# A change to a kernel

A Trainium2 kernel in Tile for eight cores. Each change is traced through the code before it is run; then its result is given, and at the end why.

## The inputs

From the reference program:

~~~python
kernel_name = 'mk_prb_d1_jaxref_r8_9901a1'
~~~

The reference program's inputs, by name, type and shape, before any split over the cores:

~~~text
L0_attn_x: bfloat16 [2, 512, 256]
L0_attn_Wq: bfloat16 [256, 256]
L0_attn_Wk: bfloat16 [256, 64]
L0_attn_Wv: bfloat16 [256, 64]
L0_attn_Wo: bfloat16 [256, 256]
L0_ffn_SU_ug: bfloat16 [256]
L0_ffn_SU_dp: bfloat16 [1024]
L0_ffn_Wscale_ug: bfloat16 [2048]
L0_ffn_Wscale_dp: bfloat16 [256]
L0_ffn_W_up: bfloat16 [1024, 256]
L0_ffn_W_gate: bfloat16 [1024, 256]
L0_ffn_W_down: bfloat16 [256, 1024]
~~~

## The kernel

This version passes the check below. Lines that stand in the diff are not repeated here, as marked.

~~~python
# ... lines 1 to 3 stand in the diff
from concourse.libnrt import PhysicalAddress, get_dma_mask_from_physical, logical_to_physical_core_id
BF = mybir.dt.bfloat16
F32 = mybir.dt.float32
ALU = mybir.AluOpType
ACTF = mybir.ActivationFunctionType
AX = mybir.AxisListType
GROUPS = [list(range(8))]
def input_shard_spec():
    g = ("core_b", "hbm")
    return {
        "L0_attn_x": ("core_a", None, None),
        "L0_ffn_W_up": (g, None),
        "L0_ffn_W_gate": (g, None),
        "L0_ffn_SU_dp": (g,),
    }
def _const_tables():
    bf = ml_dtypes.bfloat16
    p = np.arange(128)
    ident = np.eye(128, dtype=np.float32)
    had = np.array([[(-1.0) ** bin(a & b).count("1") for b in p] for a in p], dtype=np.float32)
# ... lines 24 to 39 stand in the diff
    return es
def kernel(tc, ins, outs):
    nc = tc.nc
    out = outs[0]
# ... lines 44 to 306 stand in the diff
                me = arm.pa.phys
                dst = logical_to_physical_core_id(base, arm.node_id_4)
                pa = PhysicalAddress.from_phys(dst, node_id=arm.node_id_4)
                es = _mask(me, dst, 16)
                mask = sum(1 << e for e in es[:8])
                cc.remote_dma_fused([bass.RemoteDMATransfer(dma_engine_mask=mask, srcs=[fin[:]],
                                     dsts=[bass.Dst(gath[:, rank, :], rid=pa.rid, pnc=pa.pnc, write_sem=s_out.sem)])])
                if rank == 0:
                    cc.wait_inc(s_out, 64, acquire=[gath[:]])
        ov = out[:, :, :].rearrange("b (p i) d -> p b (i d)", i=4)
        nc.sync.dma_start(out=ov, in_=gath[:].rearrange("p (b i) d -> p b (i d)", b=2))
~~~

## The check

Each version is built for the chip and then run in the instruction-level simulator with its race detector on. The run must end, and the outputs must be finite and agree with the reference within bounds. A version can fail by a data race, a semaphore race, a deadlock, NaN or inf, wrong values, a read of memory that it has not written, or a refusal by the build. The simulator fills memory that was never written with NaN and refuses most reads of bytes that still belong to an earlier tile. Tile gives a tile its slot at its first write; tiles of one tag take their slots in the order in which the code first writes them, while other ready work may be reordered; a deadlock over slots is found when the kernel is built.

## Change 1, to the kernel above

~~~diff
--- before.py
+++ after.py
@@ -1,3 +1,4 @@
+from contextlib import ExitStack
 import numpy as np
 import ml_dtypes
 from concourse import bass, mybir
@@ -24,16 +25,35 @@
     sel = np.zeros((128, 4, 32), np.float32)
     for q in p:
         sel[q, :, q % 32] = 1.0
-    common = np.concatenate([ident, had, -had, sel.reshape(128, 128)], axis=1).astype(bf)
-    own = np.zeros((4, 128, 136), np.float32)
+    aug = np.zeros((128, 8), np.float32)
+    aug[:, 0] = p % 32 == 16
+    common = np.concatenate([ident, aug, had, -had, sel.reshape(128, 128)], axis=1).astype(bf)
+    own = np.zeros((4, 128, 640), np.float32)
     h4 = np.array([[(-1.0) ** bin(a & b).count("1") for b in range(4)] for a in range(4)])
     for i in range(4):
         key = (4 * np.arange(32)[None, :] + np.arange(4)[:, None]).reshape(-1)
         tok = 4 * (p % 32) + i
         own[i, :, 0:128] = np.where(key[None, :] > tok[:, None], -1e30, 0.0)
-        own[i, :, 128:132] = h4[i][None, :]
-        own[i, :, 132] = (p % 32 == 16).astype(np.float32)
+        for a in range(4):
+            own[i, :, 128 + 128 * a:256 + 128 * a] = h4[i, a] * ident
     return common, own.astype(bf)
+ORDER = """
+xe1:A xe0:D wtr0:P svT:D xq0:D we0:D xq1:D K0:P K1:P diag0:D Q0:P Q1:P we1:A fold1:P qT3:D kT:A diag1:D suh:G
+A3:P qTr:D m3_1:D svb:P m3_0:D svT2:A A20_2:P wF1:A fold0:P wF0:A dT0:P p3lo:P dT1:P m20_3:D dTe:A m20_2:D
+g1:P g0:P q3lo:D A20_0:P B3_0:P sgh:G th1:A m3_2:D m3_3:D sc1:G sc2:G th0:A h1_1:D e3_1:A e3_0:A u1:P us1:A
+V:P m20_0:D p20hi:P u0:P us0:A gwm:P m20_1:D vaug:A q20hi:D h1_0:D p20lo:P q20lo:D p3hi:P gwe:A B20_2:P
+e20_3:A A1_2:P q3hi:D e20_2:A B20_0:P h_0:D m1_2:D h_1:D B3_2:P e3_2:A A1_0:P e20_0:A dn0:P m1_3:D m1_1:D
+dn1:P e3_3:A m1_0:D p1:P q1:D pe0:A pv20_0:P pv20_3:P pv20_2:P B1:P e20_1:A e1_2:A pv3_0:P pv3_3:P pe1:D
+pv3_1:P pv3_2:P pv20_1:P e1_0:A f20a:D pv1_2:P pv1_0:P e1_1:A send:G e1_3:A pv1_1:P f3a:D pv1_3:P f1a:D
+f20b:P f3b:P f20c:D FX:P f1b:P f3c:D f1c:D FR:P FW:P fin:D
+"""
+BANKS = """
+a1_0:2 a1_1:6 a1_2:6 a1_3:1 a20_0:2 a20_1:0 a20_2:1 a20_3:7 a3_0:0 a3_1:4 a3_2:3 a3_3:5 b1_0:2 b1_1:7 b1_2:6
+b1_3:1 b20_0:5 b20_1:3 b20_2:0 b20_3:2 b3_0:7 b3_1:4 b3_2:4 b3_3:7 dp:2 fp0:6 fp1:2 gp:7 kp:0 n1:2 n20hi:4
+n20lo:5 n3hi:4 n3lo:0 op:1 pg0:1 pg1:6 po0:0 po1:4 pu0:3 pu1:5 pv1:6 pv20:5 pv3:0 qp:1 svp:3 svp2:6 tp1:6
+tp20:5 tp3:0 tw0:4 tw1:2 tx0:0 tx1:1 vp:6
+"""
+NWARM = 9
 def _mask(src, dst, n, skip=0):
     free = get_dma_mask_from_physical(src, dst)
     es = [e for e in range(16) if free >> e & 1]
@@ -44,263 +64,444 @@
     common_np, own_np = _const_tables()
     common_d = nc.inline_tensor(common_np, name="ctab")
     own_d = nc.inline_tensor(own_np, name="otab")
-    pid_sp = nc.sync.partition_id()
-    i_sp = pid_sp & 3
-    pid_pe = nc.tensor.partition_id()
-    i_pe = pid_pe & 3
+    ET = mybir.EngineType
     x_d = ins["L0_attn_x"]
     with (
         tc.sbuf_pool(name="const", bufs=1) as cp,
         tc.sbuf_pool(name="work", bufs=1) as wp,
         tc.sbuf_pool(name="rot", bufs=3) as rp,
-        tc.psum_pool(name="ps", bufs=8) as pp,
+        ExitStack() as stack,
+        tc.manual_schedule(),
     ):
-        def ps(dt=F32):
-            n = 512 if dt == F32 else 1024
-            return pp.tile([128, n], dt, name="ps", tag="ps")
+        order = [e.split(":") for e in ORDER.split()]
+        bank_of = {k: int(v) for k, v in (e.split(":") for e in BANKS.split())}
+        pools = [stack.enter_context(tc.psum_pool(name=f"pb{b}", bufs=1)) for b in range(8)]
+        tiles = {}
+        def T(name, dt=F32):
+            if name not in tiles:
+                b = bank_of[name]
+                tiles[name] = pools[b].tile([128, 512 if dt == F32 else 1024], dt, name=f"pb{b}", tag=f"pb{b}")
+            return tiles[name]
         x_sb = cp.tile([128, 4, 256], BF, name="x_sb")
         xv = x_d[0].rearrange("(p i) d -> p i d", i=4)
+        common = cp.tile([128, 520], BF, name="common")
+        wk_sb = cp.tile([128, 2, 64], BF, name="wk_sb")
+        wq_sb = cp.tile([128, 2, 256], BF, name="wq_sb")
+        own = cp.tile([128, 640], BF, name="own")
+        wv_sb = cp.tile([128, 2, 64], BF, name="wv_sb")
+        up_sb = cp.tile([128, 2, 256], BF, name="up_sb")
+        ga_sb = cp.tile([128, 2, 256], BF, name="ga_sb")
+        sva = cp.tile([6, 128], BF, name="sva")
+        svb = cp.tile([4, 128], BF, name="svb")
+        wd_sb = cp.tile([128, 2, 1024], BF, name="wd_sb")
+        wo_sb = cp.tile([64, 4, 256], BF, name="wo_sb")
+        x_own = cp.tile([128, 256], BF, name="x_own")
+        std = wp.tile([128, 4], F32, name="std")
+        eps = wp.tile([128, 1], F32, name="eps")
+        dmy = wp.tile([128, 8], F32, name="dmy")
+        fill = wp.tile([128, 512], BF, name="fill")
+        wkp = cp.tile([128, 2, 4, 32], BF, name="wkp")
+        wqp = cp.tile([128, 2, 4, 4, 32], BF, name="wqp")
+        nmz = wp.tile([128, 4, 4, 32], BF, name="nmz")
+        vaug = wp.tile([128, 4, 4, 17], BF, name="vaug")
+        gath = wp.tile([128, 8, 256], BF, name="gath")
+        def kxm(w):
+            return w[:, :].rearrange("(c p) n -> p c n", p=128)
         nc.sync.dma_start(out=x_sb[:, 0:2, :], in_=xv[:, 0:2, :])
-        common = cp.tile([128, 512], BF, name="common")
         nc.scalar.dma_start(out=x_sb[:, 2:4, :], in_=xv[:, 2:4, :])
-        nc.scalar.dma_start(out=common[:], in_=common_d[:, :])
-        ident = common[:, 0:128]
-        had = common[:, 128:256]
-        nhad = common[:, 256:384]
-        sel = common[:, 384:512]
-        wk_sb = cp.tile([128, 2, 64], BF, name="wk_sb")
-        nc.sync.dma_start(out=wk_sb[:], in_=ins["L0_attn_Wk"][:, :].rearrange("(c p) n -> p c n", p=128))
-        wq_sb = cp.tile([128, 2, 256], BF, name="wq_sb")
-        nc.sync.dma_start(out=wq_sb[:], in_=ins["L0_attn_Wq"][:, :].rearrange("(c p) n -> p c n", p=128))
-        own = cp.tile([128, 136], BF, name="own")
+        nc.vector.memset(fill[:], 0.0)
+        nc.vector.memset(eps[:], 1e-5)
+        nc.vector.memset(dmy[:], 1.0)
+        nc.scalar.activation(out=dmy[:, 5:6], in_=eps[:], func=ACTF.Sqrt)
+        nc.vector.memset(wkp[:], 0.0)
+        nc.vector.memset(wqp[:], 0.0)
+        nc.vector.memset(nmz[:], 0.0)
+        nc.vector.memset(vaug[:], 1.0)
+        wu = pools[bank_of["tw0"]].tile([128, 512], F32, name="wu", tag=f"pb{bank_of['tw0']}")
+        for k in range(NWARM):
+            nc.tensor.matmul(wu[:], lhsT=fill[:, 0:128], rhs=fill[:], start=True, stop=True)
+        nc.scalar.dma_start(out=common[:, 0:136], in_=common_d[:, 0:136])
+        nc.sync.dma_start(out=wk_sb[:], in_=kxm(ins["L0_attn_Wk"]))
+        nc.scalar.dma_start(out=ga_sb[:], in_=kxm(ins["L0_ffn_W_gate"]))
+        nc.sync.dma_start(out=up_sb[:], in_=kxm(ins["L0_ffn_W_up"]))
+        nc.scalar.dma_start(out=wq_sb[:], in_=kxm(ins["L0_attn_Wq"]))
+        nc.gpsimd.dma_start(out=sva[0:2, :], in_=ins["L0_ffn_SU_ug"][:].rearrange("(c p) -> c p", p=128))
+        nc.gpsimd.dma_start(out=sva[2:4, :], in_=ins["L0_ffn_SU_dp"][:].rearrange("(c p) -> c p", p=128))
+        nc.gpsimd.dma_start(out=sva[4:6, :], in_=ins["L0_ffn_Wscale_dp"][:].rearrange("(c p) -> c p", p=128))
+        nc.gpsimd.memset(gath[:], 0.0)
+        i_ve = nc.vector.partition_id() & 3
+        nc.vector.tensor_copy(out=dmy[:, 4:5], in_=dmy[:, bass.ds(i_ve, 1)])
+        i_sp = nc.sync.partition_id() & 3
         nc.sync.dma_start(out=own[:], in_=own_d[bass.ds(i_sp, 1), :, :].rearrange("o p n -> p (o n)"))
-        mneg = own[:, 0:128]
-        wv_sb = cp.tile([128, 2, 64], BF, name="wv_sb")
-        nc.sync.dma_start(out=wv_sb[:], in_=ins["L0_attn_Wv"][:, :].rearrange("(c p) n -> p c n", p=128))
-        up_sb = cp.tile([128, 2, 256], BF, name="up_sb")
-        nc.scalar.dma_start(out=up_sb[:], in_=ins["L0_ffn_W_up"][:, :].rearrange("(c p) n -> p c n", p=128))
-        ga_sb = cp.tile([128, 2, 256], BF, name="ga_sb")
-        nc.sync.dma_start(out=ga_sb[:], in_=ins["L0_ffn_W_gate"][:, :].rearrange("(c p) n -> p c n", p=128))
-        sv = cp.tile([10, 128], BF, name="sv")
+        nc.sync.dma_start(out=common[:, 136:520], in_=common_d[:, 136:520])
         wsu = ins["L0_ffn_Wscale_ug"][:].rearrange("(u i c p) -> u i c p", u=2, i=4, c=2)
         for u in range(2):
-            nc.sync.dma_start(out=sv[2 * u:2 * u + 2, :], in_=wsu[u, bass.ds(i_sp, 1), :, :].rearrange("i c p -> (i c) p"))
-        nc.sync.dma_start(out=sv[4:6, :], in_=ins["L0_ffn_SU_ug"][:].rearrange("(c p) -> c p", p=128))
-        nc.sync.dma_start(out=sv[6:8, :], in_=ins["L0_ffn_SU_dp"][:].rearrange("(c p) -> c p", p=128))
-        nc.sync.dma_start(out=sv[8:10, :], in_=ins["L0_ffn_Wscale_dp"][:].rearrange("(c p) -> c p", p=128))
-        wd_sb = cp.tile([128, 2, 1024], BF, name="wd_sb")
-        nc.sync.dma_start(out=wd_sb[:], in_=ins["L0_ffn_W_down"][:, :].rearrange("(c p) n -> p c n", p=128))
-        wo_sb = cp.tile([64, 4, 256], BF, name="wo_sb")
+            nc.sync.dma_start(out=svb[2 * u:2 * u + 2, :], in_=wsu[u, bass.ds(i_sp, 1), :, :].rearrange("i c p -> (i c) p"))
+        nc.sync.dma_start(out=wd_sb[:], in_=kxm(ins["L0_ffn_W_down"]))
+        nc.sync.dma_start(out=wv_sb[:], in_=kxm(ins["L0_attn_Wv"]))
         wov = ins["L0_attn_Wo"][:, :].rearrange("(g h d) e -> g d h e", g=4, h=4)
         for g in range(4):
             nc.sync.dma_start(out=wo_sb[16 * g:16 * g + 16], in_=wov[g])
-        wkp = cp.tile([128, 2, 4, 32], BF, name="wkp")
-        wqp = cp.tile([128, 2, 4, 4, 32], BF, name="wqp")
-        nc.gpsimd.memset(wkp[:], 0.0)
-        nc.gpsimd.memset(wqp[:], 0.0)
-        nmz = wp.tile([128, 4, 4, 32], BF, name="nmz")
-        nc.gpsimd.memset(nmz[:], 0.0)
-        vaug = wp.tile([128, 4, 4, 17], BF, name="vaug")
-        nc.gpsimd.memset(vaug[:], 1.0)
+        nc.sync.dma_start(out=x_own[:], in_=xv[:, bass.ds(i_sp, 1), :].rearrange("p o d -> p (o d)"))
+        ident = common[:, 0:128]
+        aug = common[:, 128:129]
+        had = common[:, 136:264]
+        nhad = common[:, 264:392]
+        sel = common[:, 392:520]
+        mneg = own[:, 0:128]
         xn = wp.tile([128, 4, 256], BF, name="xn")
         mv = wp.tile([128, 4, 2], F32, name="mv")
         rstd = wp.tile([128, 4], F32, name="rstd")
-        std = wp.tile([128, 4], F32, name="std")
-        eps = wp.tile([128, 1], F32, name="eps")
-        nc.gpsimd.memset(eps[:], 1e-5)
-        for t in range(4):
+        def bn(t):
             st = rp.tile([128, 6], F32, name="st")
             nc.vector.bn_stats(out=st[:], in_=x_sb[:, t, :])
+            return st
+        def ag(t, st):
             nc.vector.bn_aggr(out=mv[:, t, :], in_=st[:])
-        for hf in range(2):
+        def sq(hf):
             s = slice(2 * hf, 2 * hf + 2)
             nc.scalar.activation(out=std[:, s], in_=mv[:, s, 1], func=ACTF.Sqrt, bias=eps[:, 0:1])
+        def rc(hf):
+            s = slice(2 * hf, 2 * hf + 2)
             nc.vector.reciprocal(out=rstd[:, s], in_=std[:, s])
-        for t in range(4):
+        xnT = wp.tile([128, 2, 4, 4, 32], BF, name="xnT")
+        tx = [T("tx0", BF), T("tx1", BF)]
+        def nrm(t):
             nc.vector.tensor_scalar(out=xn[:, t, :], in0=x_sb[:, t, :], scalar1=mv[:, t, 0:1], scalar2=rstd[:, t:t + 1],
                                     op0=ALU.subtract, op1=ALU.mult)
+            for c in range(2):
+                nc.tensor.transpose(tx[c][:, t * 128:(t + 1) * 128], xn[:, t, c * 128:(c + 1) * 128], ident)
+        wT = wp.tile([128, 2, 512], BF, name="wT")
+        def wtr(hc):
+            t = T(f"tw{hc}", BF)
+            for u, w in ((1, ga_sb), (0, up_sb)):
+                for c in range(2):
+                    nc.tensor.transpose(t[:, u * 256 + c * 128:u * 256 + (c + 1) * 128], w[:, c, hc * 128:(hc + 1) * 128], ident)
+        s0, s1 = bn(0), bn(1)
+        ag(0, s0)
+        ag(1, s1)
+        sq(0)
+        s2, s3 = bn(2), bn(3)
+        rc(0)
+        ag(2, s2)
+        ag(3, s3)
+        sq(1)
+        nc.tensor.transpose(T("svp", BF)[:, 0:6], sva[:], ident[0:6, 0:6])
+        nrm(0)
+        nrm(1)
+        wtr(1)
+        rc(1)
+        nrm(2)
+        nrm(3)
+        nc.scalar.activation(out=dmy[:, 6:7], in_=std[:, 3:4], func=ACTF.Exp)
         nc.gpsimd.tensor_copy(out=wkp[:, :, :, 0:16], in_=wk_sb[:].rearrange("p c (g d) -> p c g d", g=4))
         for c in range(2):
             nc.gpsimd.tensor_copy(out=wqp[:, c, :, :, 0:16], in_=wq_sb[:, c, :].rearrange("p (g h d) -> p h g d", g=4, h=4))
-        xnT = wp.tile([128, 2, 4, 4, 32], BF, name="xnT")
-        for c in range(2):
-            tp = ps(BF)
-            for t in range(4):
-                nc.tensor.transpose(tp[:, t * 128:(t + 1) * 128], xn[:, t, c * 128:(c + 1) * 128], ident)
-            src = tp[:, 0:512].rearrange("p (i kb q) -> p i kb q", i=4, kb=4)
-            dst = xnT[:, c].rearrange("p kb i q -> p i kb q")
-            if c == 0:
-                nc.vector.tensor_copy(out=dst, in_=src)
-            else:
-                nc.scalar.copy(out=dst, in_=src)
-        own32 = wp.tile([128, 8], F32, name="own32")
-        nc.vector.tensor_copy(out=own32[:], in_=own[:, 128:136])
-        kT = wp.tile([128, 4, 4, 32], BF, name="kT")
-        kp = ps()
-        for c in range(2):
-            nc.tensor.matmul(kp[:], lhsT=wkp[:, c].rearrange("p g d -> p (g d)"), rhs=xnT[:, c].rearrange("p kb i q -> p (kb i q)"),
-                             start=(c == 0), stop=(c == 1))
-        nc.scalar.activation(out=kT[:].rearrange("p kb i q -> p (kb i q)"), in_=kp[:],
-                             func=ACTF.Identity, scale=0.25, bias=own32[:, 4:5])
-        qT = wp.tile([128, 4, 4, 32], BF, name="qT")
-        qp = ps()
-        qv = qp[:].rearrange("p (j h q) -> p j h q", j=4, h=4)
-        first = True
-        for c in range(2):
-            for h in range(4):
-                nc.tensor.matmul(qv[:, :, h, :], lhsT=wqp[:, c, h].rearrange("p g d -> p (g d)"),
-                                 rhs=xnT[:, c, :, bass.ds(i_pe, 1), :].rearrange("p kb o q -> p kb (o q)"),
-                                 start=first, stop=(c == 1), skip_group_check=True)
-                first = False
-        nc.vector.tensor_copy(out=qT[:].rearrange("p j h q -> p (j h q)"), in_=qp[:])
-        vp = ps()
-        for kb in range(4):
-            for c in range(2):
-                nc.tensor.matmul(vp[:, kb * 64:(kb + 1) * 64], lhsT=xnT[:, c, kb].rearrange("p i q -> p (i q)"),
-                                 rhs=wv_sb[:, c, :], start=(c == 0), stop=(c == 1))
-        nc.scalar.copy(out=vaug[:, :, :, 0:16], in_=vp[:, 0:256].rearrange("p (kb g d) -> p kb g d", kb=4, g=4))
-        svp = ps(BF)
-        nc.tensor.transpose(svp[:, 0:10], sv[:], ident[0:10, 0:10])
-        svT = wp.tile([128, 10], F32, name="svT")
-        nc.vector.tensor_copy(out=svT[:], in_=svp[:, 0:10])
+        svT = wp.tile([128, 6], F32, name="svT")
+        svT2 = wp.tile([128, 4], F32, name="svT2")
+        suh = wp.tile([128, 2], F32, name="suh")
         sgh = wp.tile([128, 2], F32, name="sgh")
         sc = wp.tile([128, 2], F32, name="sc")
-        suh = wp.tile([128, 2], F32, name="suh")
-        wss = wp.tile([128, 2, 4], F32, name="wss")
-        nc.gpsimd.tensor_scalar(out=sgh[:], in0=svT[:, 2:4], scalar1=0.5, scalar2=None, op0=ALU.mult)
-        nc.gpsimd.tensor_mul(out=sc[:], in0=sgh[:], in1=svT[:, 0:2])
-        nc.gpsimd.tensor_mul(out=sc[:], in0=sc[:], in1=svT[:, 6:8])
-        nc.gpsimd.tensor_scalar(out=suh[:], in0=svT[:, 4:6], scalar1=1.0 / 16.0, scalar2=None, op0=ALU.mult)
-        for co in range(2):
-            nc.gpsimd.tensor_scalar(out=wss[:, co, :], in0=own32[:, 0:4], scalar1=svT[:, 8 + co:9 + co], scalar2=None, op0=ALU.mult)
-        diag = wp.tile([128, 2, 4, 128], BF, name="diag")
-        for co in range(2):
-            for a in range(4):
-                nc.gpsimd.tensor_scalar(out=diag[:, co, a, :], in0=ident, scalar1=wss[:, co, a:a + 1], scalar2=None, op0=ALU.mult)
-        wT = wp.tile([128, 2, 512], BF, name="wT")
-        for hc in range(2):
-            tp = ps(BF)
-            for u, w in enumerate((up_sb, ga_sb)):
-                for c in range(2):
-                    nc.tensor.transpose(tp[:, u * 256 + c * 128:u * 256 + (c + 1) * 128], w[:, c, hc * 128:(hc + 1) * 128], ident)
-            nc.vector.tensor_copy(out=wT[:, hc, :], in_=tp[:, 0:512])
+        xq = wp.tile([128, 2, 4, 32], BF, name="xq")
+        kT = wp.tile([128, 4, 4, 32], BF, name="kT")
+        qT = wp.tile([128, 4, 4, 32], BF, name="qT")
+        qTf = qT[:].rearrange("p j h q -> p (j h q)")
+        diag = wp.tile([128, 2, 512], BF, name="diag")
         wF = wp.tile([128, 2, 512], BF, name="wF")
-        for m in range(2):
-            fp = ps()
-            for c in range(2):
-                nc.tensor.matmul(fp[:], lhsT=(nhad if (m and c) else had), rhs=wT[:, c, :], start=(c == 0), stop=(c == 1))
-            nc.scalar.activation(out=wF[:, m, :], in_=fp[:], func=ACTF.Identity, scale=suh[:, m:m + 1])
         dT = wp.tile([128, 2, 256], BF, name="dT")
-        dp = ps()
-        for bc in range(2):
-            for co in range(2):
-                for a in range(4):
-                    nc.tensor.matmul(dp[:, bc * 256 + co * 128:bc * 256 + (co + 1) * 128],
-                                     lhsT=wd_sb[:, co, a * 256 + bc * 128:a * 256 + (bc + 1) * 128], rhs=diag[:, co, a, :],
-                                     start=(a == 0), stop=(a == 3))
-        nc.scalar.copy(out=dT[:].rearrange("p b e -> p (b e)"), in_=dp[:])
         gw = wp.tile([128, 2, 256], BF, name="gw")
-        gp = ps()
-        for m in range(2):
-            for c in range(2):
-                nc.tensor.matmul(gp[:, m * 256:(m + 1) * 256], lhsT=(nhad if (m and c) else had), rhs=dT[:, c, :],
-                                 start=(c == 0), stop=(c == 1))
-        nc.scalar.mul(out=gw[:].rearrange("p b e -> p (b e)"), in_=gp[:], mul=1.0 / 32.0)
+        qa = wp.tile([128, 4, 128], BF, name="qa")
         hT = wp.tile([128, 2, 512], BF, name="hT")
-        def ffn(m):
-            pg, pu = ps(), ps()
-            for u, pt in ((1, pg), (0, pu)):
-                for c in range(2):
-                    nc.tensor.matmul(pt[:], lhsT=wF[:, c, u * 256 + m * 128:u * 256 + (m + 1) * 128],
-                                     rhs=xnT[:, c].rearrange("p kb i q -> p i kb q"), start=(c == 0), stop=(c == 1))
-            th = rp.tile([128, 512], F32, name="th")
-            nc.scalar.activation(out=th[:], in_=pg[:], func=ACTF.Tanh, scale=sgh[:, m:m + 1])
-            h1 = rp.tile([128, 512], F32, name="h1")
-            nc.vector.scalar_tensor_tensor(out=h1[:], in0=th[:], scalar=1.0, in1=pg[:], op0=ALU.add, op1=ALU.mult)
-            nc.vector.scalar_tensor_tensor(out=hT[:, m, :], in0=h1[:], scalar=sc[:, m:m + 1], in1=pu[:], op0=ALU.mult, op1=ALU.mult)
         parts = wp.tile([128, 4, 256], BF, name="parts")
         recv = wp.tile([128, 4, 256], BF, name="recv")
-        gath = wp.tile([128, 8, 256], BF, name="gath")
-        nc.gpsimd.memset(gath[:], 0.0)
-        def ffn_down():
-            for ih in range(2):
-                po = ps()
+        attT = wp.tile([64, 4, 4, 32], BF, name="attT")
+        fin = wp.tile([128, 256], BF, name="fin")
+        def copy(e, out, in_):
+            if e == "A":
+                nc.scalar.copy(out=out, in_=in_)
+            else:
+                nc.vector.tensor_copy(out=out, in_=in_)
+        def scaled(e, out, in_, ap):
+            if e == "A":
+                nc.scalar.activation(out=out, in_=in_, func=ACTF.Identity, scale=ap)
+            else:
+                nc.vector.tensor_scalar(out=out, in0=in_, scalar1=ap, scalar2=None, op0=ALU.mult)
+        OPS = {}
+        def xe(c):
+            src = tx[c][:, 0:512].rearrange("p (i kb q) -> p i kb q", i=4, kb=4)
+            return lambda e: copy(e, xnT[:, c].rearrange("p kb i q -> p i kb q"), src)
+        def kmm(c):
+            return lambda e: nc.tensor.matmul(T("kp")[:], lhsT=wkp[:, c].rearrange("p g d -> p (g d)"),
+                                              rhs=xnT[:, c].rearrange("p kb i q -> p (kb i q)"), start=(c == 0), stop=(c == 1))
+        def qmm(c):
+            def f(e):
+                qv = T("qp")[:].rearrange("p (j h q) -> p j h q", j=4, h=4)
+                for h in range(4):
+                    nc.tensor.matmul(qv[:, :, h, :], lhsT=wqp[:, c, h].rearrange("p g d -> p (g d)"), rhs=xq[:, c],
+                                     start=(c == 0 and h == 0), stop=(c == 1), skip_group_check=True)
+            return f
+        for c in range(2):
+            OPS[f"wtr{c}"] = lambda e, c=c: wtr(c)
+            OPS[f"xe{c}"] = xe(c)
+            OPS[f"xq{c}"] = lambda e, c=c: nc.vector.tensor_copy(
+                out=xq[:, c], in_=xnT[:, c, :, bass.ds(i_ve, 1), :].rearrange("p kb o q -> p kb (o q)"))
+            OPS[f"we{c}"] = lambda e, c=c: copy(e, wT[:, c, :], T(f"tw{c}")[:, 0:512])
+            OPS[f"K{c}"] = kmm(c)
+            OPS[f"Q{c}"] = qmm(c)
+            OPS[f"diag{c}"] = lambda e, c=c: nc.vector.tensor_scalar(
+                out=diag[:, c, :], in0=own[:, 128:640], scalar1=svT[:, 4 + c:5 + c], scalar2=None, op0=ALU.mult)
+        OPS["svT"] = lambda e: copy(e, svT[:], T("svp")[:, 0:6])
+        OPS["suh"] = lambda e: nc.gpsimd.tensor_scalar(out=suh[:], in0=svT[:, 0:2], scalar1=1.0 / 16.0, scalar2=None, op0=ALU.mult)
+        def kT_ev(e):
+            if e == "A":
+                nc.scalar.activation(out=kT[:].rearrange("p kb i q -> p (kb i q)"), in_=T("kp")[:], func=ACTF.Identity, scale=0.25, bias=aug)
+            else:
+                nc.vector.tensor_scalar(out=kT[:].rearrange("p kb i q -> p (kb i q)"), in0=T("kp")[:], scalar1=0.25, scalar2=augf[:, 0:1],
+                                        op0=ALU.mult, op1=ALU.add)
+        OPS["kT"] = kT_ev
+        OPS["qT3"] = lambda e: copy(e, qTf[:, 384:512], T("qp")[:, 384:512])
+        OPS["qTr"] = lambda e: copy(e, qTf[:, 0:384], T("qp")[:, 0:384])
+        def fold(m):
+            def f(e):
+                for c in range(2):
+                    nc.tensor.matmul(T(f"fp{m}")[:], lhsT=(nhad if (m and c) else had), rhs=wT[:, c, :], start=(c == 0), stop=(c == 1))
+            return f
+        def svb_t(e):
+            nc.tensor.transpose(T("svp2", BF)[:, 0:4], svb[:], ident[0:4, 0:4])
+        OPS["svb"] = svb_t
+        OPS["svT2"] = lambda e: copy(e, svT2[:], T("svp2")[:, 0:4])
+        OPS["sgh"] = lambda e: nc.gpsimd.tensor_scalar(out=sgh[:], in0=svT2[:, 2:4], scalar1=0.5, scalar2=None, op0=ALU.mult)
+        OPS["sc1"] = lambda e: nc.gpsimd.tensor_mul(out=sc[:], in0=sgh[:], in1=svT2[:, 0:2])
+        OPS["sc2"] = lambda e: nc.gpsimd.tensor_mul(out=sc[:], in0=sc[:], in1=svT[:, 2:4])
+        def v_mm(e):
+            for kb in range(4):
+                for c in range(2):
+                    nc.tensor.matmul(T("vp")[:, kb * 64:(kb + 1) * 64], lhsT=xnT[:, c, kb].rearrange("p i q -> p (i q)"),
+                                     rhs=wv_sb[:, c, :], start=(c == 0), stop=(c == 1))
+        OPS["V"] = v_mm
+        OPS["vaug"] = lambda e: copy(e, vaug[:, :, :, 0:16], T("vp")[:, 0:256].rearrange("p (kb g d) -> p kb g d", kb=4, g=4))
+        def dT_mm(bc):
+            def f(e):
+                for co in range(2):
+                    for a in range(4):
+                        nc.tensor.matmul(T("dp")[:, bc * 256 + co * 128:bc * 256 + (co + 1) * 128],
+                                         lhsT=wd_sb[:, co, a * 256 + bc * 128:a * 256 + (bc + 1) * 128],
+                                         rhs=diag[:, co, a * 128:(a + 1) * 128], start=(a == 0), stop=(a == 3))
+            return f
+        OPS["dTe"] = lambda e: copy(e, dT[:].rearrange("p b e -> p (b e)"), T("dp")[:])
+        def gw_mm(e):
+            for m in range(2):
+                for c in range(2):
+                    nc.tensor.matmul(T("gp")[:, m * 256:(m + 1) * 256], lhsT=(nhad if (m and c) else had), rhs=dT[:, c, :],
+                                     start=(c == 0), stop=(c == 1))
+        def gw_ev(e):
+            o = gw[:].rearrange("p b e -> p (b e)")
+            if e == "A":
+                nc.scalar.mul(out=o, in_=T("gp")[:], mul=1.0 / 32.0)
+            else:
+                nc.vector.tensor_scalar(out=o, in0=T("gp")[:], scalar1=1.0 / 32.0, scalar2=None, op0=ALU.mult)
+        OPS["gwm"] = gw_mm
+        OPS["gwe"] = gw_ev
+        def a_mm(js, gs):
+            def f(e):
+                nm = "".join(map(str, js))
+                off = 0
+                for j in js:
+                    n = (j + 1) * 128
+                    for g in gs:
+                        r = slice(32 * g, 32 * g + 32)
+                        nc.tensor.matmul(T(f"a{nm}_{g}")[:, off:off + n], lhsT=qT[r, j].rearrange("p h q -> p (h q)"),
+                                         rhs=kT[r, 0:j + 1].rearrange("p kb i q -> p (kb i q)"), start=(off == 0), stop=False, skip_group_check=True)
+                    for g in gs:
+                        r = slice(32 * g, 32 * g + 32)
+                        nc.tensor.matmul(T(f"a{nm}_{g}")[:, off + n - 128:off + n], lhsT=sel[r, :], rhs=mneg[r, :],
+                                         start=False, stop=True, skip_group_check=True)
+                    off += n
+            return f
+        def a_red(js, g):
+            def f(e):
+                nm = "".join(map(str, js))
+                off = 0
+                for j in js:
+                    n = (j + 1) * 128
+                    nc.vector.tensor_reduce(out=nmz[:, j, g, 16:17], in_=T(f"a{nm}_{g}")[:, off:off + n], axis=AX.X, op=ALU.max, negate=True)
+                    off += n
+            return f
+        def jsl(js):
+            return slice(js[-1], js[0] + 1, 2) if len(js) == 2 else slice(js[0], js[0] + 1)
+        def place(js, name, g0=0, g1=4):
+            def f(e):
+                nmp = T(name)
+                for k, j in enumerate(sorted(js)):
+                    nc.tensor.matmul(nmp[32 * g0:32 * g1, k * 128:(k + 1) * 128], lhsT=nmz[:, j, g0:g1].rearrange("p g d -> p (g d)"), rhs=ident,
+                                     start=True, stop=True, skip_group_check=True)
+            return f
+        def qadd(js, name, g0=0, g1=4):
+            def f(e):
+                n = len(js)
+                r = slice(32 * g0, 32 * g1)
+                nc.vector.tensor_tensor(out=qa[r, jsl(js), :], in0=T(name)[r, 0:128 * n].rearrange("p (j n) -> p j n", j=n),
+                                        in1=qT[r, jsl(js)].rearrange("p j h q -> p j (h q)"), op=ALU.add)
+            return f
+        def b_mm(js, gs):
+            def f(e):
+                nm = "".join(map(str, js))
+                off = 0
+                for j in js:
+                    n = (j + 1) * 128
+                    for kb in range(j + 1):
+                        for g in gs:
+                            r = slice(32 * g, 32 * g + 32)
+                            nc.tensor.matmul(T(f"b{nm}_{g}")[:, off + kb * 128:off + (kb + 1) * 128], lhsT=kT[r, kb].rearrange("p i q -> p (i q)"),
+                                             rhs=qa[r, j, :], start=(kb == 0 and off == 0), stop=False, skip_group_check=True)
+                    for g in gs:
+                        r = slice(32 * g, 32 * g + 32)
+                        nc.tensor.matmul(T(f"b{nm}_{g}")[:, off + n - 128:off + n], lhsT=mneg[r, :], rhs=sel[r, :],
+                                         start=False, stop=True, skip_group_check=True)
+                    off += n
+            return f
+        P = {}
+        def b_exp(js, g):
+            def f(e):
+                nm = "".join(map(str, js))
+                n = sum(j + 1 for j in js) * 128
+                P[nm, g] = wp.tile([128, n], BF, name=f"P{nm}_{g}")
+                nc.scalar.activation(out=P[nm, g][:], in_=T(f"b{nm}_{g}")[:, 0:n], func=ACTF.Exp)
+            return f
+        def pvmul(js, g):
+            def f(e):
+                nm = "".join(map(str, js))
+                pv = T("pv" + nm)
+                off = 0
+                for j in js:
+                    o = sorted(js).index(j) * 68 + g * 17
+                    for kb in range(j + 1):
+                        nc.tensor.matmul(pv[:, o:o + 17], lhsT=P[nm, g][:, off + kb * 128:off + (kb + 1) * 128], rhs=vaug[:, kb, g, :],
+                                         start=(kb == 0), stop=(kb == j))
+                    off += (j + 1) * 128
+            return f
+        att = {}
+        def fin_a(js):
+            def f(e):
+                nm = "".join(map(str, js))
+                m = len(js)
+                rec = wp.tile([128, 4 * m], F32, name=f"rec{nm}")
+                pvv = T("pv" + nm)[:, 0:m * 68].rearrange("p (g d) -> p g d", g=4 * m)
+                nc.vector.reciprocal(out=rec[:].unsqueeze(2), in_=pvv[:, :, 16:17])
+                att[nm] = wp.tile([128, 4 * m, 16], BF, name=f"att{nm}")
+                nc.vector.tensor_tensor(out=att[nm][:], in0=pvv[:, :, 0:16], in1=rec[:].unsqueeze(2).broadcast_to([128, 4 * m, 16]), op=ALU.mult)
+            return f
+        def fin_b(js):
+            def f(e):
+                nm = "".join(map(str, js))
+                tp = T("tp" + nm, BF)
+                for k in range(len(js)):
+                    nc.tensor.transpose(tp[0:64, k * 128:(k + 1) * 128], att[nm][:, 4 * k:4 * k + 4].rearrange("p g d -> p (g d)"), ident)
+            return f
+        def fin_c(js):
+            def f(e):
+                nm = "".join(map(str, js))
+                m = len(js)
+                copy(e, attT[:, :, jsl(js), :].rearrange("p h j q -> p j h q"),
+                     T("tp" + nm)[0:64, 0:m * 128].rearrange("p (j h q) -> p j h q", j=m, h=4))
+            return f
+        OPS["A3"] = a_mm([3], (0, 1, 2, 3))
+        for p, nm in ((0, "lo"), (2, "hi")):
+            OPS[f"A20_{p}"] = a_mm([2, 0], (p, p + 1))
+            OPS[f"A1_{p}"] = a_mm([1], (p, p + 1))
+            OPS[f"p3{nm}"] = place([3], f"n3{nm}", p, p + 2)
+            OPS[f"q3{nm}"] = qadd([3], f"n3{nm}", p, p + 2)
+            OPS[f"p20{nm}"] = place([2, 0], f"n20{nm}", p, p + 2)
+            OPS[f"q20{nm}"] = qadd([2, 0], f"n20{nm}", p, p + 2)
+            OPS[f"B3_{p}"] = b_mm([3], (p, p + 1))
+            OPS[f"B20_{p}"] = b_mm([2, 0], (p, p + 1))
+        OPS["p20"] = place([2, 0], "n20")
+        OPS["q20"] = qadd([2, 0], "n20")
+        OPS["p1"] = place([1], "n1")
+        OPS["q1"] = qadd([1], "n1")
+        OPS["B1"] = b_mm([1], (0, 1, 2, 3))
+        for g in range(4):
+            for nm, js in (("3", [3]), ("20", [2, 0]), ("1", [1])):
+                OPS[f"m{nm}_{g}"] = a_red(js, g)
+                OPS[f"e{nm}_{g}"] = b_exp(js, g)
+                OPS[f"pv{nm}_{g}"] = pvmul(js, g)
+        for nm, js in (("3", [3]), ("20", [2, 0]), ("1", [1])):
+            OPS[f"f{nm}a"] = fin_a(js)
+            OPS[f"f{nm}b"] = fin_b(js)
+            OPS[f"f{nm}c"] = fin_c(js)
+        def ffn_mm(m, u):
+            def f(e):
+                for c in range(2):
+                    nc.tensor.matmul(T(f"p{'ug'[u]}{m}")[:], lhsT=wF[:, c, u * 256 + m * 128:u * 256 + (m + 1) * 128],
+                                     rhs=xnT[:, c].rearrange("p kb i q -> p i kb q"), start=(c == 0), stop=(c == 1))
+            return f
+        th = [wp.tile([128, 512], BF, name=f"th{m}") for m in range(2)]
+        us = [wp.tile([128, 512], BF, name=f"us{m}") for m in range(2)]
+        h1 = [wp.tile([128, 512], BF, name=f"h1{m}") for m in range(2)]
+        def down_mm(ih):
+            def f(e):
                 for k in range(2):
                     for m in range(2):
-                        nc.tensor.matmul(po[:, k * 256:(k + 1) * 256], lhsT=hT[:, m, (2 * ih + k) * 128:(2 * ih + k + 1) * 128],
+                        nc.tensor.matmul(T(f"po{ih}")[:, k * 256:(k + 1) * 256], lhsT=hT[:, m, (2 * ih + k) * 128:(2 * ih + k + 1) * 128],
                                          rhs=gw[:, m, :], start=(m == 0), stop=(m == 1))
-                nc.scalar.copy(out=parts[:, 2 * ih:2 * ih + 2, :].rearrange("p k e -> p (k e)"), in_=po[:])
-        attT = wp.tile([64, 4, 4, 32], BF, name="attT")
-        def scores_max(j):
-            n = (j + 1) * 128
-            for g in range(4):
-                r = slice(32 * g, 32 * g + 32)
-                sp = ps()
-                nc.tensor.matmul(sp[:, 0:n], lhsT=qT[r, j].rearrange("p h q -> p (h q)"),
-                                 rhs=kT[r, 0:j + 1].rearrange("p kb i q -> p (kb i q)"), start=True, stop=False, skip_group_check=True)
-                nc.tensor.matmul(sp[:, n - 128:n], lhsT=sel[r, :], rhs=mneg[r, :], start=False, stop=True, skip_group_check=True)
-                nc.vector.tensor_reduce(out=nmz[:, j, g, 16:17], in_=sp[:, 0:n], axis=AX.X, op=ALU.max, negate=True)
-        qa = wp.tile([128, 4, 128], BF, name="qa")
-        def attend(j):
-            n = (j + 1) * 128
-            nmp = ps()
-            nc.tensor.matmul(nmp[:, 0:128], lhsT=nmz[:, j].rearrange("p g d -> p (g d)"), rhs=ident, start=True, stop=True)
-            nc.vector.tensor_tensor(out=qa[:, j, :], in0=nmp[:, 0:128], in1=qT[:, j].rearrange("p h q -> p (h q)"), op=ALU.add)
-            pv = ps()
-            for g in range(4):
-                r = slice(32 * g, 32 * g + 32)
-                sp = ps()
-                for kb in range(j + 1):
-                    nc.tensor.matmul(sp[:, kb * 128:(kb + 1) * 128], lhsT=kT[r, kb].rearrange("p i q -> p (i q)"),
-                                     rhs=qa[r, j, :], start=(kb == 0), stop=False, skip_group_check=True)
-                nc.tensor.matmul(sp[:, n - 128:n], lhsT=mneg[r, :], rhs=sel[r, :], start=False, stop=True, skip_group_check=True)
-                P = rp.tile([128, 512], BF, name="P")
-                nc.scalar.activation(out=P[:, 0:n], in_=sp[:, 0:n], func=ACTF.Exp)
-                for kb in range(j + 1):
-                    nc.tensor.matmul(pv[:, g * 17:(g + 1) * 17], lhsT=P[:, kb * 128:(kb + 1) * 128], rhs=vaug[:, kb, g, :],
-                                     start=(kb == 0), stop=(kb == j))
-            rec = rp.tile([128, 4], F32, name="rec")
-            pvv = pv[:, 0:68].rearrange("p (g d) -> p g d", g=4)
-            nc.vector.reciprocal(out=rec[:].unsqueeze(2), in_=pvv[:, :, 16:17])
-            att = rp.tile([128, 4, 16], BF, name="att")
-            nc.vector.tensor_tensor(out=att[:], in0=pvv[:, :, 0:16], in1=rec[:].unsqueeze(2).broadcast_to([128, 4, 16]), op=ALU.mult)
-            tp = ps(BF)
-            nc.tensor.transpose(tp[0:64, 0:128], att[:].rearrange("p g d -> p (g d)"), ident)
-            nc.vector.tensor_copy(out=attT[:, :, j, :], in_=tp[0:64, 0:128].rearrange("p (h q) -> p h q", h=4))
-        scores_max(3)
-        ffn(0)
-        ffn(1)
-        ffn_down()
+            return f
+        def h_mul(m):
+            def f(e):
+                g = nc.vector if e == "D" else nc.gpsimd
+                g.tensor_tensor(out=hT[:, m, :], in0=h1[m][:], in1=us[m][:], op=ALU.mult)
+            return f
+        for m in range(2):
+            OPS[f"fold{m}"] = fold(m)
+            OPS[f"wF{m}"] = lambda e, m=m: scaled(e, wF[:, m, :], T(f"fp{m}")[:], suh[:, m:m + 1])
+            OPS[f"dT{m}"] = dT_mm(m)
+            OPS[f"g{m}"] = ffn_mm(m, 1)
+            OPS[f"u{m}"] = ffn_mm(m, 0)
+            OPS[f"th{m}"] = lambda e, m=m: nc.scalar.activation(out=th[m][:], in_=T(f"pg{m}")[:], func=ACTF.Tanh, scale=sgh[:, m:m + 1])
+            OPS[f"us{m}"] = lambda e, m=m: scaled(e, us[m][:], T(f"pu{m}")[:], sc[:, m:m + 1])
+            OPS[f"h1_{m}"] = lambda e, m=m: nc.vector.scalar_tensor_tensor(
+                out=h1[m][:], in0=th[m][:], scalar=1.0, in1=T(f"pg{m}")[:], op0=ALU.add, op1=ALU.mult)
+            OPS[f"h_{m}"] = h_mul(m)
+            OPS[f"dn{m}"] = down_mm(m)
+            OPS[f"pe{m}"] = lambda e, m=m: copy(e, parts[:, 2 * m:2 * m + 2, :].rearrange("p k e -> p (k e)"), T(f"po{m}")[:])
+        def f_x(e):
+            nc.tensor.matmul(T("op")[:, 0:256], lhsT=ident, rhs=x_own[:], start=True, stop=False, skip_group_check=True)
+        def f_r(e):
+            for k in range(4):
+                nc.tensor.matmul(T("op")[:, 0:256], lhsT=ident, rhs=recv[:, k, :], start=False, stop=False, skip_group_check=True)
+        def f_w(e):
+            for h in range(4):
+                nc.tensor.matmul(T("op")[:, 0:256], lhsT=attT[:, h].rearrange("p j q -> p (j q)"), rhs=wo_sb[:, h, :], start=False,
+                                 stop=(h == 3), skip_group_check=True)
+        OPS["FX"] = f_x
+        OPS["FR"] = f_r
+        OPS["FW"] = f_w
+        OPS["fin"] = lambda e: copy(e, fin[:], T("op")[:, 0:256])
+        names = [n for n, _ in order]
+        cut = max(names.index(n) for n in ("suh", "sgh", "sc1", "sc2")) + 1
+        for n, e in order[:cut]:
+            OPS[n](e)
         with tc.collective(replica_groups=GROUPS, shared_outs=[recv[:], gath[:]], sems=2) as cc:
             s_ffn, s_out = cc.sems
-            for arm in tc.SwitchCoreId([mybir.EngineType.Pool], n=512):
-                base = arm.logical - arm.logical % 8
-                rank = arm.logical % 8
-                me = arm.pa.phys
-                tr, used = [], 0
-                for k in range(4):
-                    dst = logical_to_physical_core_id(base + rank // 4 * 4 + k, arm.node_id_4)
-                    pa = PhysicalAddress.from_phys(dst, node_id=arm.node_id_4)
-                    es = [e for e in _mask(me, dst, 4) if not used >> e & 1][:4]
-                    assert len(es) == 4
-                    mask = sum(1 << e for e in es)
-                    used |= mask
-                    tr.append(bass.RemoteDMATransfer(dma_engine_mask=mask, srcs=[parts[:, k, :]],
-                                                     dsts=[bass.Dst(recv[:, rank % 4, :], rid=pa.rid, pnc=pa.pnc, write_sem=s_ffn.sem)]))
-                cc.remote_dma_fused(tr)
-            cc.wait_inc(s_ffn, 16, acquire=[recv[:]])
-            attend(3)
-            for j in (2, 1, 0):
-                scores_max(j)
-                attend(j)
-            op = ps()
-            nc.tensor.matmul(op[:, 0:256], lhsT=ident, rhs=x_sb[:, bass.ds(i_pe, 1), :].rearrange("p o n -> p (o n)"), start=True, stop=False)
-            for k in range(4):
-                nc.tensor.matmul(op[:, 0:256], lhsT=ident, rhs=recv[:, k, :], start=False, stop=False)
-            for h in range(4):
-                nc.tensor.matmul(op[:, 0:256], lhsT=attT[:, h].rearrange("p j q -> p (j q)"), rhs=wo_sb[:, h, :], start=False, stop=(h == 3))
-            fin = wp.tile([128, 256], BF, name="fin")
-            nc.vector.tensor_copy(out=fin[:], in_=op[:, 0:256])
+            def send_parts(e):
+                for arm in tc.SwitchCoreId([mybir.EngineType.Pool], n=512):
+                    base = arm.logical - arm.logical % 8
+                    rank = arm.logical % 8
+                    me = arm.pa.phys
+                    tr, used = [], 0
+                    for k in range(4):
+                        dst = logical_to_physical_core_id(base + rank // 4 * 4 + k, arm.node_id_4)
+                        pa = PhysicalAddress.from_phys(dst, node_id=arm.node_id_4)
+                        es = [e for e in _mask(me, dst, 4) if not used >> e & 1][:4]
+                        assert len(es) == 4
+                        mask = sum(1 << e for e in es)
+                        used |= mask
+                        tr.append(bass.RemoteDMATransfer(dma_engine_mask=mask, srcs=[parts[:, k, :]],
+                                                         dsts=[bass.Dst(recv[:, rank % 4, :], rid=pa.rid, pnc=pa.pnc, write_sem=s_ffn.sem)]))
+                    cc.remote_dma_fused(tr)
+                cc.wait_inc(s_ffn, 16, acquire=[recv[:]])
+            OPS["send"] = send_parts
+            for n, e in order[cut:]:
+                OPS[n](e)
             for arm in tc.SwitchCoreId([mybir.EngineType.Pool], n=512):
                 base = arm.logical - arm.logical % 8
                 rank = arm.logical % 8
~~~

### Trace

**1. Hunks in order.**
- Import: `ExitStack` is added.
- Tables: `common` grows to 520 columns (ident, aug, had, -had, sel). `own` becomes [4,128,640], with four `h4[i,a]*ident` blocks.
- `ORDER`, `BANKS` and `NWARM` are new.
- Pools: one 8-buffer PSUM pool becomes eight pools `pb0..pb7` with `bufs=1`, under `tc.manual_schedule()`.
- Loads: `sv[10]` splits into `sva[6]` and `svb[4]`. `x_own` and the warm-up tile `wu` are added. Some memsets move to VectorE.
- `xq` replaces the dynamic PE slice. `aug` in bf16 replaces `own32` as a bias.
- Scores for j=2 and j=0 share a bank. The max placement is split into lo and hi halves.
- FFN intermediates become bf16 `th`, `us`, `h1`.
- The collective opens after `sc2`; `send` is one entry of the order.

**2. Table offsets.** Widths 128+8+128+128+128 = 520. `ident` 0:128, `aug` 128, `had` 136:264, `nhad` 264:392 and `sel` 392:520 match. The two loads of `common` cover 0:136 and 136:520, so no column stays unwritten. In `own`, `mneg` is 0:128 and `diag` reads 128:640. Before, the diagonal was ident times `h4[i,a]` times Wscale_dp; now `svT[:, 4 + c]` supplies Wscale_dp, and rows 4:6 of `sva` hold it. `suh` takes 0:2 (SU_ug) and `sc2` takes 2:4 (SU_dp). `svT2` 0:2 and 2:4 are u=0 and u=1. All agree with the old indices.

**3. Can a bank be first written before its previous tile was last read in code order?** Each bank is walked along the order:
- Bank 0: tx0 (xe0), kp (kT), a3_0 (m3_0), n3lo (q3lo), a20_1 (m20_1), b20_2 (e20_2), po0 (pe0), pv3 (f3a), tp3. Writers K0, A3, p3lo, A20_0, B20_2, dn0, pv3_0, f3b each follow the reader in front.
- Bank 1: tx1 (xe1), qp (qTr), a20_2 (m20_2), pg0 (h1_0), a1_3 (m1_3), b1_3 (e1_3), op at FX. `e1_3:A` precedes `FX:P`.
- Bank 2: tw1 (we1), fp1 (wF1), dp (dTe), a20_0 (m20_0), b20_3 (e20_3), a1_0 (m1_0), n1 (q1), b1_0 (e1_0).
- Bank 3: svp (svT), a3_2 (m3_2), pu0 (us0), b20_1 (e20_1).
- Bank 4: wu, tw0 (we0), a3_1 (m3_1), b3_1 (e3_1), n20hi (q20hi), n3hi (q3hi), b3_2 (e3_2), po1 (pe1).
- Bank 5: a3_3 (m3_3), pu1 (us1), n20lo (q20lo), b20_0 (e20_0), pv20 (f20a), tp20.
- Bank 6: svp2 (svT2), fp0 (wF0), pg1 (h1_1), vp (vaug), a1_2 (m1_2), a1_1 (m1_1), b1_2 (e1_2), pv1 (f1a), tp1.
- Bank 7: a20_3 (m20_3), b3_0 (e3_0), gp (gwe), b3_3 (e3_3), b1_1 (e1_1).
Every handover is in order, and all engines' streams follow one linear sequence, so no slot cycle is found.

**4. Value order.** A3 needs `qT[r,3]` (`qT3`) and `kT`; both precede. A20_2 follows `qTr`. p3lo follows m3_0 and m3_1; p3hi follows m3_2 and m3_3; p20hi and p20lo follow their two maxima; p1 follows all four m1. B3_0, B20_2, B20_0, B3_2 and B1 follow q3lo, q20hi, q20lo, q3hi and q1. `P["20",1]` exists at `pv20_1` since `e20_1` came earlier; `P["1",3]` from `e1_3` precedes `pv1_3`. g1 reads both `wF` halves, after wF1 and wF0. `hT` is complete before dn0. `pe0`, `pe1` precede `send`. `th1` follows `sgh`, and `us1` follows `sc2`.

**5. Written bits in the shared bank.** `a_mm([2, 0])`: j=2 starts at columns 0:384 with `start=(off == 0)` true, clearing the bank's bits. The mask adds on 256:384. j=0 then has off=384 and start false. Its bits are clear, so it overwrites, and its mask adds. `b_mm` does the same: only kb=0 of j=2 starts, kb=1 and 2 meet clear bits, then 384:512. For `pv20`, each 17-column group begins with start and finishes before the next start; cleared bits leave its data alone. Q has one start, at c=0, h=0, and c=1 adds.

**6. Do row tiles collide?** The Trainium skill's PSUM page reports an error for writes from different row tiles into one bank and quadrant. A3's g=0..3 use banks 0,4,3,5. A20_2 uses 1,7; B20_0 uses 5,3; B3_2 uses 4,7; B1 uses 2,7,6,1. Distinct everywhere, and reuse is separated by a reader.

**7. Half placement.** For hi, output partitions are 64:128 and `nmz[:, j, 2:4]` gives 64 stationary columns. `qadd` reads exactly those rows, 128 or 256 columns. k=0 is j=0, k=1 is j=2, and `slice(0, 3, 2)` selects j=0,2. `pvmul` puts j=0 at 0 and j=2 at 68, and `fin_c` uses the same slice. Rows outside the half are not read.

**8. Names.** `augf` is never defined. It sits in the branch for `e != "A"`, and the order says `kT:A`, so it is not evaluated. Lambdas in loops bind `c=c` or `m=m`. Every entry of the order has an `OPS` key.

**9. Legality.** `bias=aug` is a bf16 pointer, where fp32 stood before. The Trainium skill's ScalarE pages allow per-partition SBUF pointers and name no dtype bar; this remains a question for the builder. GpSimd gets only SBUF operands (`suh`, `sgh`, `sc`, copies). PSUM transposes of 6 and 4 columns are even. `qadd` and `h1` have one PSUM input each.

**10. Small tiles.** `st` has three slots and four tiles; s3 follows `ag(0, s0)`. `dmy` columns 0..3 are set before the dynamic read. The Exp warm-up reads `std[:, 3:4]`, written by `sq(1)`. `th`, `us`, `h1`, `P` and `att` carry distinct names, so they do not share a slot if the name is the tag.

**11. Collective.** The memset of `gath` still precedes entry. `FR` reads `recv` after `wait_inc(s_ffn, 16, acquire=[recv[:]])`. Counts are unchanged: four senders deliver to each core. Pool has no compute after `send`, so its blocking wait stops nobody feeding a peer.

**12. Precision.** `h1` and `us` gain a bf16 rounding each before a product that was already stored in bf16; a modest added error.

**13. Weighing.** No fault is certain. The riskiest new access is the reuse of single-slot banks, closed by entries such as `e1_3:A` before `FX:P`. What remains is the bf16 bias and tag naming. The forecast is that the version passes.

Verdict before the run: it passes the check (chance of passing: 80 in 100).

### Result

The version passed the check.

## Why change 1 passed

A near version read memory that it had not written, or went out of bounds:

~~~text
concourse.bass_interp.WorkerFailure: Worker process crashed during simulation: 1 (exit code 1), 2 (exit code 1), 3 (exit code 1), 4 (exit code 1), 5 (exit code 1), 6 (exit code 1), 7 (exit code 1), 8 (exit code 1)
Worker 1 raised RuntimeError: Attempt to read data for sbuf tensor mv_197 (id: 29) accessed memory that's partially uninitialized
(The other workers' errors are in this exception's `raised`, and on stderr.)
~~~

From that version to this one:

~~~diff
--- before.py
+++ after.py
@@ -160,8 +160,8 @@
             nc.vector.bn_aggr(out=mv[:, t, :], in_=st[:])
         def sq(hf):
-            s = slice(hf, 4, 2)
+            s = slice(2 * hf, 2 * hf + 2)
             nc.scalar.activation(out=std[:, s], in_=mv[:, s, 1], func=ACTF.Sqrt, bias=eps[:, 0:1])
         def rc(hf):
-            s = slice(hf, 4, 2)
+            s = slice(2 * hf, 2 * hf + 2)
             nc.vector.reciprocal(out=rstd[:, s], in_=std[:, s])
         xnT = wp.tile([128, 2, 4, 4, 32], BF, name="xnT")
~~~

The tightest spot is the LayerNorm prologue. Before the change, every `bn_aggr` ran before any square root. Now the code runs `ag(0, s0)`, `ag(1, s1)`, `sq(0)`, then `rc(0)`, and only afterwards `ag(2, s2)`, `ag(3, s3)`, `sq(1)`. So `sq(0)` may read only tokens 0 and 1 of `mv`, the sole entries written by then. `s = slice(2 * hf, 2 * hf + 2)` gives 0:2 for hf=0 and 2:4 for hf=1, which fits. `rc(0)` fills `rstd` 0 and 1 before `nrm(0)` and `nrm(1)`; `rc(1)` fills 2 and 3 before `nrm(2)` and `nrm(3)`.

The near version's `slice(hf, 4, 2)` makes `sq(0)` read `mv[:, 0]` and `mv[:, 2]`, and token 2 is written only by the later `ag(2, s2)`. The message names `mv_197` as partially uninitialized, which fits that half-written read; the message names no instruction, but by the code `sq(0)` is the only read of `mv` placed before `ag(2, s2)`. By the code, its `nrm(1)` would also have read `rstd` 1 before `rc(1)` (not run that far).

The deciding rule follows from the check, the message and this kernel's code: most reads, that of `mv` by `sq(0)` among them, must follow, in code order, a write of those bytes. The old kernel's complete loop over `t` protected either slicing. The single-slot banks hold by the printed `ORDER`.

On a chip. No chip run of this version is shown, and a pass in the simulator leaves that open.

The trace in hindsight. The forecast was right. Steps 3 and 4 decided it, and their bank and value orders recount correctly. The place the near version broke was not traced: step 10 checks `st` slots and `std[:, 3:4]`, but never the `mv` entries that `sq(0)` reads before `ag(2, s2)`.

Step 11 is false in "its blocking wait stops nobody": here `cc.wait_inc` on the slot `s_ffn`, without `block_collective=True`, executes nothing and holds no engine; later accesses of `recv` on this core wait for the 16. Step 12 is incomplete: `th` also changes from fp32 to bf16, which adds a third rounding.

The result settles that the builder takes the bf16 `bias=aug` and that the names in step 10 cause no failure here; the tag naming there was a guess.

To carry over. When a full loop of statistics is split into halves interleaved with their consumers, evaluate each consumer's slice by hand and check that every index in it was written by the calls placed before it.
